# A change to a kernel

A Trainium2 kernel in raw Bass. Each change is traced through the code before it is run; then its result is given, and at the end why.

## The inputs

From the reference program:

~~~python
kernel_name = 'mk_adj_preln_d4_adj_r2_645b92'
~~~

The reference program's inputs, by name, type and shape:

~~~text
x: float32 [64, 128, 128]
adj: float32 [64, 128, 128]
L0_gnn_pool_p: float32 [128]
L0_gnn_W_ih: float32 [384, 128]
L0_gnn_W_hh: float32 [384, 128]
L0_gnn_b_ih: float32 [384]
L0_gnn_b_hh: float32 [384]
L0_gnn_W0: float32 [1, 128, 128]
L1_gnn_W_ioux: float32 [256, 128]
L1_gnn_b_ioux: float32 [256]
L1_gnn_W_iouh: float32 [256, 128]
L1_gnn_b_iouh: float32 [256]
L1_gnn_W_coux: float32 [128, 128]
L1_gnn_b_coux: float32 [128]
L1_gnn_W_couh: float32 [128, 128]
L1_gnn_b_couh: float32 [128]
L2_gnn_eps: float32 [1]
L2_gnn_W1: float32 [128, 256]
L2_gnn_b1: float32 [256]
L2_gnn_W2: float32 [256, 128]
L2_gnn_b2: float32 [128]
L3_gnn_W_rel: float32 [128, 128]
L3_gnn_b_rel: float32 [128]
L3_gnn_W_root: float32 [128, 128]
L3_gnn_ln_gamma: float32 [128]
L3_gnn_ln_beta: float32 [128]
~~~

## The kernel

This version passes the check below. Parts that the changes do not touch are left out, as marked.

~~~python
from contextlib import ExitStack
import concourse.bass as bass
from concourse import mybir
F32 = mybir.dt.float32
BF16 = mybir.dt.bfloat16
ALU = mybir.AluOpType
ACT = mybir.ActivationFunctionType
AX_X = mybir.AxisListType.X
P = 128
UN = 4
BLK = 8
GB = P // BLK
PRO = 24
RING = 2 * UN
SB = 4
LAG = 3
BAND = BLK + LAG - 1
LN_EPS = 1e-5
def need(eng, sem, count):
    if isinstance(count, int) and count <= 0:
        return
    eng.wait_ge(sem, count)
# ... lines 23 to 41 left out
def at(tile, t):
    if isinstance(t, int):
        return tile[:, t, :]
    return tile[:, bass.ds(t, 1), :].rearrange("p a d -> p (a d)")
def rows(tensor, t):
    if isinstance(t, int):
        return tensor[t, :, :]
    return tensor[bass.ds(t, 1), :, :].rearrange("a n m -> n (a m)")
def graph_layers(nc, d, out):
    x, adj = d["x"], d["adj"]
    T, N, D = x.shape
    NBLK = N // BLK
    NG = T // GB
    assert N == P and D == P and T * BLK == 512
    at_scr = nc.dram_tensor("at_scr", (T, N, N), F32, kind="Internal").ap()
    an_scr = nc.dram_tensor("an_scr", (T, N, N), F32, kind="Internal").ap()
    c_scr = nc.dram_tensor("c_scr", (N * BAND, T), F32, kind="Internal").ap()
    h_scr = nc.dram_tensor("h_scr", (N, T, D), F32, kind="Internal").ap()
    with ExitStack() as ctx:
        def sb(name, shape):
            return ctx.enter_context(nc.sbuf_tensor(name, shape, F32))
        def sem(name):
            return ctx.enter_context(nc.semaphore(name))
        banks = [ctx.enter_context(nc.psum_tensor(f"bank{i}", [P, 512], F32)) for i in range(8)]
        ident = sb("ident", [P, P])
# ... lines 67 to 87 left out
        x_res = sb("x_res", [P, T, D])
        xh = sb("xh", [P, 2, N, T])
        h_t, xpb = xh[:, 0, :, :], xh[:, 1, :, :]
        far_cols = NG * NG * NG * SB * BLK
        bdiag = sb("bdiag", [P, (SB + 1) * SB // 2 * T * BLK + 3 * far_cols])
        RUN = [(SB - e) * BLK for e in range(SB)]
        bd_near, o = [], 0
        for run in RUN:
            bd_near.append(bdiag[:, o:o + T * run].rearrange("p (g b i) -> p g b i", g=NG, b=GB))
            o += T * run
        bd_far = bdiag[:, o:o + 3 * far_cols].rearrange("p (c g b i) -> p c g b i", c=3, g=GB, b=SB)
        near_cols = o
        first = sb("first", [P, 52 * T])
        adj_s = first[:, 0:UN * N].rearrange("p (u n) -> p u n", u=UN)
        an_s = first[:, UN * N:2 * UN * N].rearrange("p (u n) -> p u n", u=UN)
        h_a = first[:, 2 * UN * N:3 * UN * N].rearrange("p (u n) -> p u n", u=UN)
# ... lines 104 to 126 left out
        h_b = sb("h_b", [P, UN, D])
# ... lines 128 to 147 left out
        r_ps, z_ps, n_ps = sem("r_gate_sum"), sem("z_gate_sum"), sem("n_gate_sum")
        r_done, z_done, n_done = sem("r_ready"), sem("z_ready"), sem("n_ready")
        hn_done, pre_done, zo_done, m_done, w_ready, omz_done = (sem("hn_scaled"), sem("n_input_ready"), sem("zw_ready"),
                                                       sem("omz_n_ready"), sem("w_ready"), sem("omz_ready"))
        wt_ps, wn_sb = sem("w_new_turned"), sem("w_new_copied")
        out_ps, x1_done = sem("layer0_product"), sem("x1_ready")
        mask_done = sem("adjn_masked")
        cleared = sem("block_diagonals_cleared")
        stB, mvB, rsB0, rsB = sem("stats_b"), sem("mean_var_b"), sem("var_eps_b"), sem("rstd_b")
        nmB, hB = sem("mean_rstd_b"), sem("h_b_ready")
        ht_ps, ht_sb = sem("h_b_turned"), sem("h_t_ready")
        bR, bZ, bN, bAT, bSB, bXA, bW, bO = banks
        def ring(w):
            return slots1[:, w % UN, 2 + w // UN, :]
        W_IH, W_HH, W_0, W_IX, W_IH1, W_CX, W_CH = 0, 3, 6, 7, 9, 11, 12
        def alone(eng):
# ... lines 164 to 177 stand in the diff
        h8 = slots1[:, :, :, :]
        cnt_of = [BLK - 1 - k + (BLK if k >= BLK - LAG else 0) for k in range(BLK)]
        cf_first = [sum(cnt_of[:k]) for k in range(BLK + 1)]
        def cf(k, i):
            o = (cf_first[k] + i) * T
            return first[:, o:o + T]
        coef = early[0:T, 0:N * BAND]
        CHUNKS = N * BAND // P
        cf_turned = wide[:, 0:CHUNKS, :]
        def h32(s):
            tile = early[:, 0:GB * P] if s == 0 else xpb[:, (s - 1) * SB * BLK:s * SB * BLK, :].rearrange("p n b -> p (n b)")
            return tile.rearrange("p (g d) -> p g d", d=P)
        def wide_rows(n):
            return max(0, min(cnt_of[n % BLK], N - 1 - n) - 1)
        def mults(n):
            return sum(1 for i in range(n + 1) if wide_rows(i) > 0)
        def state_and_next(n):
            h_n = xh[:, 0, n, :]
# ... lines 196 to 202 stand in the diff
        s_ctp, s_cts, s_cst = sem("coef_turned"), sem("coef_copied"), sem("coef_stored")
# ... lines 204 to 222 stand in the diff
            return min(SB * (e // SB) + SB, NBLK - 1)
        def group_nodes(e):
            return max(0, e * BLK - LAG), min(N, (e + 1) * BLK - LAG)
        def far_nodes(s):
            return max(0, s * SB * BLK - LAG), (s + 1) * SB * BLK - LAG
        taken = [0]
        slot_space = bdiag[:, :]
        def slots(width=1):
            first = taken[0]
            taken[0] += UN * width
            return slot_space[:, first * P:taken[0] * P].rearrange("p (u n) -> p u n", u=UN)
        st3 = sb("st3", [P, 3, UN, 6])
        mv3 = sb("mv3", [P, 3, UN, 2])
        rs3 = sb("rs3", [P, 3, UN, 3])
        ae_in, ac_in, ae_s = slots(), slots(), slots()
        x2_s, h2_s, agg_s, hid_s = slots(), slots(), slots(), slots(2)
# ... lines 239 to 264 left out
        def _(sp):
            sp.dma_start(x_res[:, 0:PRO, :], x[0:PRO, :, :].rearrange("t n d -> n t d")).then_inc(s_xload[0], 16)
            loads = [0]
            def w(dst, src):
                sp.dma_start(dst, src).then_inc(s_wload, 16)
                loads[0] += 1
            for i, name in ((W_IH, "L0_gnn_W_ih"), (W_HH, "L0_gnn_W_hh"), (W_IX, "L1_gnn_W_ioux"),
                            (W_IH1, "L1_gnn_W_iouh"), (W_CX, "L1_gnn_W_coux"), (W_CH, "L1_gnn_W_couh")):
                c = d[name].shape[0] // P
# ... lines 274 to 277 left out
            for name in ("L0_gnn_b_ih", "L0_gnn_b_hh", "L1_gnn_b_ioux", "L1_gnn_b_iouh", "L1_gnn_b_coux",
                         "L1_gnn_b_couh", "L2_gnn_b1", "L3_gnn_ln_gamma", "L3_gnn_ln_beta"):
                c = d[name].shape[0] // P
# ... lines 281 to 289 left out
            def load_late():
                for dst, src in ((w1[:, :, :], d["L2_gnn_W1"].rearrange("p (c k) -> p c k", c=2)),
# ... lines 292 to 296 left out
                    sp.dma_start(dst, src).then_inc(s_wload3, 16)
            def load_adj(t, q, u, w):
# ... lines 299 to 301 left out
                src = rows(adj, t)
                sp.dma_start(adj_s[:, u, :], src).then_inc(adj_in[u], 16)
            def store_at(t, q, u, w):
                need(sp, at_sb, t + 1)
                dst = rows(at_scr, t)
                sp.dma_start(dst, pa_s[:, u, 1, :]).then_inc(at_out[u], 16)
            def store_adjn(t, q, u, w):
                need(sp, adjn_done, t + 1)
                dst = rows(an_scr, t)
                sp.dma_start(dst, an_s[:, u, :]).then_inc(s_anout[u], 16)
# ... lines 312 to 314 left out
            band = bass.AP(an_scr.tensor, 1, [[N * N, T], [N + 1, N - 1], [1, BAND]])
            sp.wait_ge(s_wt_sb, 5)
            sp.dma_start(coef[:, 0:(N - 1) * BAND].rearrange("b (n i) -> b n i", i=BAND), band).then_inc(s_cts, 16)
            def load_near(e):
                if e % SB == 0 and e > 0:
                    sp.wait_ge(s_acc, e)
                n0, n1 = group_nodes(e)
                run = (near_last(e) - e) * BLK
                for b in range(GB):
                    src = bass.AP(an_scr.tensor, b * NG * N * N + n0 * N + (e + 1) * BLK,
                                  [[N, n1 - n0], [N * N, NG], [1, run]])
                    sp.dma_start(bd_near[e % SB][b:(n1 - n0) * GB:GB, :, b, 0:run], src).then_inc(s_near[e % 2], 16)
            def load_coef_row(m, k):
                n = m * BLK + k
                rows_ = min(cnt_of[k], N - 1 - n)
                src = bass.AP(c_scr.tensor, n * BAND * T, [[0, P], [1, rows_ * T]])
                sp.dma_start(first[:, cf_first[k] * T:(cf_first[k] + rows_) * T], src).then_inc(s_cf[k], 16)
            def store_states(e, count):
                n0, n1 = group_nodes(e)
                sp.wait_ge(s_ta, count)
                sp.dma_start(h_scr[n0:n1, :, :].rearrange("k (b g) d -> (k b) (g d)", g=NG),
                             h8[0:(n1 - n0) * GB, e % SB, :, :].rearrange("p g d -> p (g d)")).then_inc(s_hscr, 16)
            sp.wait_ge(s_cts, 17)
# ... lines 338 to 346 left out
                sp.wait_ge(at_out[u], 16 * (T // UN))
            for m in range(NBLK):
                if 0 < m < NBLK - 1:
                    load_near(m)
                for k in range(BLK):
                    n = m * BLK + k
                    if m < NBLK - 1:
                        sp.wait_ge(s_p2, mults(n))
                        if (m + 1) * BLK + k < N - 1:
                            load_coef_row(m + 1, k)
                    if k == BLK - LAG:
                        store_states(m, m + 1)
                        if m in (SB - 1, 2 * SB - 1, 3 * SB - 1):
                            s = m // SB
                            n0, n1 = far_nodes(s)
# ... lines 362 to 370 stand in the diff
                src = rows(at_scr, t)
                sp.dma_start(ae_in[:, u, :], src).then_inc(in_ld[u], 16)
            def load_x(t, q, u, w):
                need(sp, q_x2, t - UN + 1)
                sp.dma_start(h_in[:, u, :], h_scr[:, t, :] if isinstance(t, int) else
                             h_scr[:, bass.ds(t, 1), :].rearrange("n a d -> n (a d)")).then_inc(in_ld[u], 16)
            def load_ac(t, q, u, w):
                need(sp, q_cvp, t - UN + 1)
                src = rows(at_scr, t)
                sp.dma_start(ac_in[:, u, :], src).then_inc(ac_ld[u], 16)
            def store_out(t, q, u, w):
                need(sp, q_o, t + 1)
                dst = rows(out, t)
                sp.dma_start(dst, o_s[:, u, :]).then_inc(o_st[u], 16)
            sp.wait_ge(s_hscr, 16 * (NBLK + 1))
            sp.wait_ge(s_job_read, len(JOBS))
            sp.wait_ge(s_acc, NBLK - 1)
# ... lines 388 to 391 left out
        def _(pool):
# ... lines 393 to 395 left out
            g.memset(ident[:, :], 0.0).then_inc(s_const, 1)
            g.memset(below[:, :], 1.0).then_inc(s_const, 1)
            pool.wait_ge(s_const, 4)
            g.affine_select(out=ident[:, :], in_=ident[:, :], compare_op=ALU.not_equal, fill=1.0, base=0,
# ... lines 400 to 425 left out
                    alone(pool)
                g.affine_select(out=ring(w), in_=an_s[:, u, :], compare_op=ALU.is_ge, fill=0.0, base=0,
                                pattern=[[-1, P]], channel_multiplier=1).then_inc(mask_done, 1)
            def one_minus_z(t, q, u, w):
                need(pool, m_done, t)
                need(pool, z_done, t + 1)
                if not isinstance(t, int):
                    alone(pool)
                g.tensor_scalar(omz_s[:, :], z_s[:, :], -1.0, 1.0, ALU.mult, ALU.add).then_inc(omz_done, 1)
            def gate_z(t, q, u, w):
                need(pool, w_ready, t + 1)
                g.tensor_tensor(zw_s[:, :], z_s[:, :], w_s[:, u % 2, :], ALU.mult).then_inc(zo_done, 1)
            pipeline(pool, T, [(8, one_minus_z), (8, gate_z), (2, rstd(mv_a, rsA0, mvA, rsA, rs_a)),
                               (11, rstd(mv_b, rsB0, mvB, rsB, rs_b, hB)), (7, mask_adj)])
            def load_far(s, window, done):
# ... lines 441 to 452 stand in the diff
            pool.wait_ge(s_job_read, 4)
            load_far(0, 3, s_far[0])
            pool.wait_ge(s_job_read, 8)
            load_far(1, 3, s_far[0])
            pool.wait_ge(s_job_read, 12)
            load_far(2, 3, s_far[1])
            pool.wait_ge(s_setp, 5)
            def adj_eps(t, q, u, w):
                need(pool, q_agp, t - UN + 1)
                need(pool, in_ld[u], 32 * (q + 1))
                g.tensor_tensor(ae_s[:, u, :], ae_in[:, u, :], eye_eps[:, :], ALU.add).then_inc(q_ae, 1)
            def x2b(t, q, u, w):
                need(pool, q_x2, t + 1)
                if not isinstance(t, int):
                    alone(pool)
# ... lines 468 to 472 left out
        def _(act):
            a = nc.scalar
            a.preload_act_table_set("sigmoid_and_others")
            for c in range(4):
                n = min(4, 13 - 4 * c)
                act.wait_ge(s_wt_ps, c + 1)
                a.activation(w_t[:, 4 * c:4 * c + n, :], banks[c][:, 0:n * P], ACT.Copy).then_inc(s_wt_sb, 1)
            a.activation(bcol[:, :], banks[3][:, P:P + 16], ACT.Copy).then_inc(s_wt_sb, 1)
            act.wait_ge(s_wt_sb, 5)
            a.activation(w_s[:, 0, :], w_t[:, W_0, :], ACT.Copy).then_inc(w_ready, 1)
            act.wait_ge(s_setp, 3)
            act.wait_ge(s_rpn, 1)
            def sig_r(t, q, u, w):
                need(act, r_ps, t + 1)
                need(act, hn_done, t)
                a.activation(r_s[:, :], bR[:, 0:P], ACT.Sigmoid, bias=bias[:, 0:1]).then_inc(r_done, 1)
            def sig_z(t, q, u, w):
                need(act, z_ps, t + 1)
                need(act, zo_done, t)
                a.activation(z_s[:, :], bZ[:, 0:P], ACT.Sigmoid,
# ... lines 493 to 497 left out
            def copy_at(t, q, u, w):
# ... lines 499 to 501 left out
                a.activation(pa_s[:, u, 1, :], bAT[:, 0:P], ACT.Copy).then_inc(at_sb, 1)
            def relu_a(t, q, u, w):
                need(act, xa_ps, t - UN + 1)
                need(act, nmA, q * 2 + u // 2 + 1)
                a.activation(h_a[:, u, :], at(x_res, t), ACT.Relu, bias=rs_a[:, u, 2:3],
                             scale=rs_a[:, u, 1:2]).then_inc(hA, 1)
            def tanh_score(t, q, u, w):
                need(act, pick_done, t - UN + 1)
                need(act, sc_done, t + 1)
                a.activation(th[:, u, :], score[:, u, :], ACT.Tanh, scale=rpn[:, 0:1]).then_inc(th_done, 1)
            def copy_xa(t, q, u, w):
                need(act, out_ps, t - UN + 1)
                need(act, xa_ps, t + 1)
                a.activation(xa_s[:, u, :], bXA[:, 0:2 * P], ACT.Copy).then_inc(xa_sb, 1)
            def copy_wn(t, q, u, w):
                need(act, out_ps, t - 1)
                need(act, wt_ps, t + 1)
                a.activation(wn_s[:, u % 2, :], bW[:, 0:P], ACT.Copy).then_inc(wn_sb, 1)
            def relu_b(t, q, u, w):
                need(act, ht_ps, t - UN + 1)
                need(act, nmB, q * 2 + u // 2 + 1)
                a.activation(h_b[:, u, :], at(x_res, t), ACT.Relu, bias=rs_b[:, u, 2:3],
                             scale=rs_b[:, u, 1:2]).then_inc(hB, 1)
            def copy_ht(t, q, u, w):
                need(act, wt_ps, min(t + 6, T) if isinstance(t, int) else t + 6)
                need(act, ht_ps, t + 1)
                if isinstance(t, int):
                    dst = xh[:, :, :, t:t + 1]
                else:
                    alone(act)
                    dst = xh[:, :, :, bass.ds(t, 1)]
                a.activation(dst, bW[:, P:3 * P].rearrange("p (c n a) -> p c n a", c=2, a=1),
                             ACT.Copy).then_inc(ht_sb, 1)
            pipeline(act, T, [(8, sig_r), (8, sig_z), (5, tanh_score), (8, tanh_n), (3, copy_at), (6, copy_xa),
                              (9, copy_wn), (4, relu_a), (13, relu_b), (14, copy_ht)])
            def gates(n):
                col = n % BLK * T
                need(act, s_rx, n)
                act.wait_ge(s_r2p, n + 1)
                a.activation(rg[:, :], bR[:, col:col + T], ACT.Sigmoid, bias=bias[:, 2:3]).then_inc(s_r2, 1)
                need(act, s_zx, n)
                act.wait_ge(s_z2p, n + 1)
# ... lines 544 to 550 stand in the diff
                need(act, s_hscr, 16 * (e - SB + 1))
                need(act, s_acc, SB * (e // SB) if e < NBLK else 0)
                act.wait_ge(s_tp, e + 1)
                a.activation(h8[0:(n1 - n0) * GB, e % SB, :, :], bank_tr[0:(n1 - n0) * GB, :].rearrange(
                    "p (g d) -> p g d", d=P), ACT.Copy).then_inc(s_ta, 1)
            for n in range(N):
                m, k = n // BLK, n % BLK
                gates(n)
                act.wait_ge(s_c2p, n + 1)
# ... lines 560 to 576 stand in the diff
                need(act, q_nm[0], q * 2 + u // 2 + 1)
                a.activation(h2_s[:, u, :], x2_s[:, u, :], ACT.Relu, bias=rs3[:, 0, u, 2:3],
                             scale=rs3[:, 0, u, 1:2]).then_inc(q_h2, 1)
            def copy_agg(t, q, u, w):
                need(act, q_hip, (t - UN + 1) // 2 if isinstance(t, int) else 2 * q + (u // 2) - 1)
                need(act, q_agp, t + 1)
                a.activation(agg_s[:, u, :], (banks[0], banks[7])[u % 2][:, 0:P], ACT.Copy).then_inc(q_ags, 1)
            def hidden(t, q, u, w):
                if u % 2 == 0:
                    return
                need(act, q_w2p, t - UN + 1)
                need(act, q_hip, q * 2 + u // 2 + 1)
                for c in range(2):
                    a.activation(hid_s[:, u // 2, c, :], banks[1][:, 2 * c * P:2 * (c + 1) * P], ACT.Relu,
                                 bias=bcol[:, 12 + c:13 + c]).then_inc(q_his, 1)
            def relu3(t, q, u, w):
# ... lines 593 to 595 left out
                a.activation(h3_s[:, u, :], x3_s[:, u, :], ACT.Relu, bias=rs3[:, 1, u, 2:3],
                             scale=rs3[:, 1, u, 1:2]).then_inc(q_h3, 1)
            def norm_h3(t, q, u, w):
                need(act, q_n3p, t - UN + 1)
                need(act, q_nm[2], q * 2 + u // 2 + 1)
                a.activation(n3_s[:, u, :], h3_s[:, u, :], ACT.Identity, bias=rs3[:, 2, u, 2:3],
                             scale=rs3[:, 2, u, 1:2]).then_inc(q_n3, 1)
            def turn_g(t, q, u, w):
                need(act, q_cvp, t - UN + 1)
                need(act, q_n3p, t + 1)
                a.activation(g3_s[:, u, :], banks[3][:, 0:P], ACT.Identity, bias=bcol[:, 15:16],
                             scale=bcol[:, 14:15]).then_inc(q_g3, 1)
            def copy_y1(t, q, u, w):
                need(act, q_cvp, t - UN + 1)
                need(act, q_y1p, t + 1)
                a.activation(y1_s[:, u, :], banks[4 + u % 2][:, 0:P], ACT.Copy).then_inc(q_y1, 1)
# ... lines 612 to 614 left out
        def _(dve):
# ... lines 616 to 618 left out
            v.scalar_tensor_tensor(out=junk[:, 0, :], in0=p_bc[:, :], scalar=1.0, in1=p_bc[:, :], op0=ALU.mult,
                                   op1=ALU.mult, accum_out=pn2[:, :]).then_inc(s_setp, 1)
# ... lines 621 to 625 left out
            v.tensor_scalar(bias[:, 5:6], bias[:, 3:4], -1.0, None, ALU.mult).then_inc(s_setp, 1)
            dve.wait_ge(s_const, 7)
            def spread_of(src, st, st_sem):
                def step(t, q, u, w):
                    v.bn_stats(st[:, u, :], src(t, u)).then_inc(st_sem, 1)
# ... lines 631 to 639 left out
            def mean_rstd(mv, rs, rs_sem, h_sem, out_sem):
                def step(t, q, u, w):
# ... lines 642 to 646 left out
                    v.scalar_tensor_tensor(out=rs[:, two, 2:3], in0=mv[:, two, 0:1], scalar=-1.0, in1=rs[:, two, 1:2],
                                           op0=ALU.mult, op1=ALU.mult).then_inc(out_sem, 1)
                return step
            def score_a(t, q, u, w):
                need(dve, hA, t + 1)
                v.scalar_tensor_tensor(out=junk[:, 0, :], in0=h_a[:, u, :], scalar=1.0, in1=p_bc[:, :], op0=ALU.mult,
                                       op1=ALU.mult, accum_out=score[:, u, :]).then_inc(sc_done, 1)
            def stats_a(t, q, u, w):
                if isinstance(t, int):
                    dve.wait_ge(s_xload[t >= PRO], 16 if t < PRO else 16 * X_LOADS)
                elif not xload[0]:
# ... lines 658 to 669 left out
            def sum4(t, q, u, w):
                need(dve, dv, t * 3 + 2)
                v.tensor_scalar(dsum[:, u, 3:4], dsum[:, u, 0:1], 0.0, dsum[:, u, 2:3], ALU.not_equal,
                                ALU.mult).then_inc(dv, 1)
            def rank1(t, q, u, w):
                need(dve, sb_ps, t + 1)
                v.tensor_scalar(junk[:, 1, :], bSB[:, 0:P], score[:, u, :], 0.0, ALU.is_gt, ALU.add,
                                accum_out=cnt[:, u, 0:1])
            def rank1b(t, q, u, w):
                v.scalar_tensor_tensor(out=junk[:, 2, :], in0=bSB[:, 0:P], scalar=score[:, u, :], in1=below[:, :],
                                       op0=ALU.is_equal, op1=ALU.mult, accum_out=cnt[:, u, 1:2]).then_inc(rk, 1)
            def scale_adj(t, q, u, w):
                need(dve, s_anout[u], 16 * q)
                need(dve, mask_done, t - UN + 1)
                v.tensor_tensor(an_s[:, u, :], adj_s[:, u, :], bSB[:, P:2 * P], ALU.mult).then_inc(adjn_done, 1)
# ... lines 685 to 687 left out
            def rank3(t, q, u, w):
# ... lines 689 to 691 left out
                v.tensor_scalar(pa_s[:, u, 0, :], iota[:, :], cnt[:, u, 2:3], th[:, u, :], ALU.is_equal,
                                ALU.mult).then_inc(pick_done, 1)
            def gate_n(t, q, u, w):
                need(dve, n_ps, t + 1)
                need(dve, r_done, t + 1)
                v.scalar_tensor_tensor(out=hn_s[:, :], in0=bN[:, P:2 * P],
                                       scalar=bcol[:, 5:6], in1=r_s[:, :],
                                       op0=ALU.add, op1=ALU.mult).then_inc(hn_done, 1)
# ... lines 700 to 703 left out
            def new_w(t, q, u, w):
                need(dve, omz_done, t + 1)
                need(dve, n_done, t + 1)
                v.tensor_tensor(m_s[:, :], omz_s[:, :], n_s[:, :], ALU.mult).then_inc(m_done, 1)
# ... lines 708 to 712 left out
            def x1(t, q, u, w):
                need(dve, out_ps, t + 1)
                v.tensor_tensor(at(x_res, t), at(x_res, t), bO[:, 0:P], ALU.add).then_inc(x1_done, 1)
            def stats_b(t, q, u, w):
                need(dve, x1_done, t + 1)
                if not isinstance(t, int):
                    alone(dve)
                spread_of(lambda t, u: at(x_res, t), st_b, stB)(t, q, u, w)
            pipeline(dve, T, [(8, gate_n), (4, sum2), (8, gate_n2), (5, rank1), (5, rank1b), (8, new_w),
                              (3, mean_rstd(mv_a, rs_a, rsA, hA, nmA)), (4, sum3),
                              (12, mean_rstd(mv_b, rs_b, rsB, hB, nmB)), (8, new_w2),
                              (5, scale_adj), (5, rank2), (10, x1), (1, stats_a), (4, sum4), (5, rank3),
                              (10, stats_b), (1, aggregate(st_a, mv_a, stA, mvA)), (4, score_a), (3, row_sum),
                              (10, aggregate(st_b, mv_b, stB, mvB))])
            dve.wait_ge(s_ctp, 1)
# ... lines 728 to 739 stand in the diff
                dve.wait_ge(s_r2, n + 1)
# ... lines 741 to 777 stand in the diff
                if wide_rows(n):
                    more = wide_rows(n)
                    dve.wait_ge(s_h, n + 1)
                    need(dve, s_wide, adds[0])
                    o = (cf_first[k] + 1) * T
# ... lines 783 to 788 stand in the diff
            v.tensor_scalar(eye_eps[:, :], ident[:, :], eps1[:, 0:1], None, ALU.mult).then_inc(s_setp, 1)
            def x2(t, q, u, w):
                need(dve, q_x2b, t - UN + 1)
                need(dve, q_h2, t - UN + 1)
                need(dve, in_ld[u], 32 * (q + 1))
                v.tensor_tensor(x2_s[:, u, :], at(x_res, t), h_in[:, u, :], ALU.add).then_inc(q_x2, 1)
            def x3(t, q, u, w):
                need(dve, q_x3h, t - UN + 1)
                need(dve, q_h3, t - UN + 1)
                need(dve, q_x2b, t + 1)
                need(dve, q_w2p, t + 1)
                v.tensor_tensor(x3_s[:, u, :], at(x_res, t), (banks[2], banks[6])[u % 2][:, 0:P],
                                ALU.add).then_inc(q_x3, 1)
            def spread3(i, src, ready):
                def step(t, q, u, w):
                    need(dve, ready, t + 1)
                    v.bn_stats(st3[:, i, u, :], src[:, u, :]).then_inc(q_st[i], 1)
# ... lines 806 to 827 left out
        def _(pe):
# ... lines 829 to 831 left out
            for i in range(13):
                ins = turn(banks[i // 4][:, (i % 4) * P:(i % 4 + 1) * P], w_nat[:, i, :], ident[:, :])
                if i % 4 == 3:
                    ins.then_inc(s_wt_ps, 1)
            turn(banks[3][:, P:P + 16], b_nat[:, :], ident[0:16, 0:16]).then_inc(s_wt_ps, 1)
            pe.wait_ge(s_wt_sb, 5)
            def add(out_, l, r, start=False):
                return mm(out_, l, r, start=start, stop=True, skip_group_check=True)
            def turn_adj(t, q, u, w):
                need(pe, at_sb, t)
                need(pe, adj_in[u], 16 * (q + 1))
                turn(bAT[:, 0:P], adj_s[:, u, :], ident[:, :]).then_inc(at_ps, 1)
            def spread(t, q, u, w):
# ... lines 845 to 847 left out
                turn(bSB[:, 0:P], score[:, u, :].to_broadcast([P, P]), ident[:, :])
                turn(bSB[:, P:2 * P], dsum[:, u, 3:4].to_broadcast([P, P]), ident[:, :]).then_inc(sb_ps, 1)
            def pick_rows(t, q, u, w):
# ... lines 851 to 854 left out
                mm(bXA[:, 0:2 * P], h_a[:, u, :], pa_s[:, u, :, :].rearrange("p c n -> p (c n)"),
                   start=True, stop=True).then_inc(xa_ps, 1)
            def gru_in(t, q, u, w):
                need(pe, xa_sb, t + 1)
                for bank, done, w in ((bR, r_done, W_IH), (bZ, z_done, W_IH + 1), (bN, pre_done, W_IH + 2)):
                    need(pe, done, t)
                    add(bank[:, 0:P], w_t[:, w, :], xa_s[:, u, 0:P], True)
            def gru_state(t, q, u, w):
# ... lines 863 to 865 left out
                add(bZ[:, 0:P], w_t[:, W_HH + 1, :], w_s[:, u % 2, :]).then_inc(z_ps, 1)
            def turn_w(t, q, u, w):
# ... lines 868 to 870 left out
                turn(bW[:, 0:P], w_s[:, (u + 1) % 2, :], ident[:, :]).then_inc(wt_ps, 1)
            def layer0(t, q, u, w):
                need(pe, x1_done, t)
                need(pe, wn_sb, t + 1)
                mm(bO[:, 0:P], xa_s[:, u, P:2 * P], wn_s[:, u % 2, :], start=True, stop=True).then_inc(out_ps, 1)
            def turn_h(t, q, u, w):
# ... lines 877 to 880 left out
                turn(bW[:, P:2 * P], h_b[:, u, :], ident[:, :])
                mm(bW[:, 2 * P:3 * P], h_b[:, u, :], ring(w), start=True, stop=True).then_inc(ht_ps, 1)
            def coef_turns(t, q, u, w):
                if isinstance(t, int) and t == T - 1:
                    pe.wait_ge(s_cts, 16)
# ... lines 886 to 888 left out
                    for c in range(CHUNKS):
                        bank = (bAT, bSB)[c // 8]
                        ins = turn(bank[:, c % 8 * T:(c % 8 + 1) * T], coef[:, c * P:(c + 1) * P], ident[0:T, 0:T])
                    ins.then_inc(s_ctp, 1)
            pipeline(pe, T, [(8, gru_state), (10, layer0), (6, pick_rows), (5, spread), (14, turn_h), (9, turn_w),
                             (3, turn_adj), (7, gru_in), (13, coef_turns)])
            def own(bank, w, m, j):
                n0 = m * BLK + 2 * j
                add(bank[:, 2 * j * T:(2 * j + 2) * T], w_t[:, w, :], h_t[:, n0:n0 + 2, :].rearrange("p n b -> p (n b)"),
                    j == 0)
            def turn_group(e):
                n0, n1 = group_nodes(e)
                pe.wait_ge(s_h, n1)
                need(pe, s_ta, e)
                for gg in range(NG):
                    ins = turn(bank_tr[0:(n1 - n0) * GB, gg * P:(gg + 1) * P], states[:, n0 * T + gg:n1 * T:NG],
                               ident[:, :])
                ins.then_inc(s_tp, 1)
            def near(e, target, groups):
                n0, n1 = group_nodes(e)
# ... lines 909 to 944 stand in the diff
            pe.wait_ge(x1_done, T)
            pe.wait_ge(z_done, T)
            pe.wait_ge(pre_done, T)
            own(bR, W_IX, 0, 0)
            own(bZ, W_IX + 1, 0, 0)
            add(bR[:, 0:T], w_t[:, W_IH1, :], xpb[:, 0, :]).then_inc(s_r2p, 1)
            add(bZ[:, 0:T], w_t[:, W_IH1 + 1, :], xpb[:, 0, :]).then_inc(s_z2p, 1)
            for n in range(N):
                m, k = n // BLK, n % BLK
                goes_on = m < NBLK - 1
                if k < BLK // 2:
                    need(pe, s_hc, n)
                    own(bN, W_CX, m, k)
# ... lines 958 to 965 stand in the diff
                pe.wait_ge(s_rx, n + 1)
                add(bN[:, k * T:(k + 1) * T], w_t[:, W_CH, :], rx[:, :]).then_inc(s_c2p, 1)
                if n == N - 1:
                    break
                if k == BLK - 1:
# ... lines 971 to 987 stand in the diff
                if k in (1, 3, 5, 7):
                    pe.wait_ge(s_omz, n + 1)
                    own(bZ, W_IX + 1, *((m, k // 2 + 1) if k < BLK - 1 else (m + 1, 0)))
                pe.wait_ge(s_xa, nxt)
                add(r_col, w_t[:, W_IH1, :], xp_a)
                pe.wait_ge(s_p1, nxt)
                add(r_col, w_t[:, W_IH1, :], p1).then_inc(s_r2p, 1)
                pe.wait_ge(s_h, nxt)
                add(z_col, w_t[:, W_IH1 + 1, :], xpb[:, nxt, :]).then_inc(s_z2p, 1)
            turn_group(NBLK)
            pe.wait_ge(s_ta, NBLK + 1)
            pe.wait_ge(s_hc, N)
            pe.wait_ge(s_wload3, 16 * NW3)
            def aggregate(t, q, u, w):
                need(pe, q_ags, t - 1)
# ... lines 1003 to 1014 left out
            def mlp_out(t, q, u, w):
# ... lines 1016 to 1018 left out
                col = slice((u % 2) * P, (u % 2 + 1) * P)
                mm(bank[:, 0:P], hid_s[:, u // 2, 0, col], w2[:, 0, :], start=True, stop=False)
                mm(bank[:, 0:P], hid_s[:, u // 2, 1, col], w2[:, 1, :], start=False, stop=True).then_inc(q_w2p, 1)
            def turn_n3(t, q, u, w):
                need(pe, q_g3, t)
                need(pe, q_n3, t + 1)
                turn(banks[3][:, 0:P], n3_s[:, u, :], ident[:, :]).then_inc(q_n3p, 1)
# ... lines 1026 to 1039 left out
def kernel(**inputs):
# ... lines 1041 to 1046 left out
    for name in _INS:
        a = _np.ascontiguousarray(inputs[name])
        arrays[f"in_{name}_dram"] = a
        dram[name] = nc.dram_tensor(f"in_{name}_dram", a.shape, _mybir.dt.from_np(a.dtype), kind="ExternalInput").ap()
    out = nc.dram_tensor("out_0_dram", inputs["x"].shape, _mybir.dt.float32, kind="ExternalOutput").ap()
# ... lines 1052 to 1054 left out
~~~

## The check

Each version is built for the chip and then run in the instruction-level simulator with its race detector on. The run must end, and the outputs must be finite and agree with the reference within bounds. A version can fail by a data race, a semaphore race, a deadlock, NaN or inf, wrong values, a read of memory that it has not written, or a refusal by the build. The simulator fills memory that was never written with NaN and refuses most reads of bytes that still belong to an earlier tile.

## Change 1, to the kernel above

~~~diff
--- before.py
+++ after.py
@@ -164,14 +164,11 @@
             eng.sem_inc(s_alone, 1)
         rg = sb("rg", [P, T])
         zg = sb("zg", [P, T])
-        omz = sb("omz", [P, T])
         hc = sb("hc", [P, T])
         rx = sb("rx", [P, T])
-        c_zx = sb("c_zx", [P, T])
-        c_omz = sb("c_omz", [P, T])
-        known = sb("known", [P, 2, T])
+        terms = sb("terms", [P, 5, T])
+        omz, zx, c_omz, c_zx, xp_a = (terms[:, i, :] for i in range(5))
         fresh = sb("fresh", [P, 2, T])
-        zx, xp_a = known[:, 0, :], known[:, 1, :]
         t1, p1 = fresh[:, 0, :], fresh[:, 1, :]
         wide = sb("wide", [P, 2 * BLK + 1, T])
         p2, p2_far = wide[:, 0:BLK + 1, :], wide[:, BLK + 1:2 * BLK + 1, :]
@@ -196,7 +193,7 @@
             return bass.AP(h_n.tensor, h_n.offset, [h_n.ap[0], [(N + 1) * T, 2], [1, T]])
         s_r2p, s_z2p, s_c2p = sem("r2_sum"), sem("z2_sum"), sem("c2_sum")
         s_r2, s_z2, s_omz, s_hc = sem("r2_ready"), sem("z2_ready"), sem("omz2_ready"), sem("hc_ready")
-        s_rx, s_zx, s_czx, s_comz = sem("rx_ready"), sem("zx_ready"), sem("c_zx_ready"), sem("c_omz_ready")
+        s_rx, s_zx, s_cc = sem("rx_ready"), sem("zx_ready"), sem("c_terms_ready")
         s_xa, s_p1, s_t1, s_h = sem("xp_known_part"), sem("p1_ready"), sem("t1_ready"), sem("h_and_next_xp_ready")
         s_p2, s_wide = sem("p2_ready"), sem("wide_added")
         s_cf = [sem(f"coef_row{k}") for k in range(BLK)]
@@ -204,19 +201,19 @@
         s_near = [sem(f"near_adj{e}") for e in range(2)]
         s_far = [sem("far_adj"), sem("far_adj_last")]
         s_tp, s_ta = sem("states_turned"), sem("states_copied")
-        s_acc, s_base = sem("block_sum"), sem("block_sum_copied")
-        s_job, s_job_read = sem("far_sum"), sem("far_sum_copied")
+        s_acc, s_acc_read = sem("near_sum"), sem("near_sum_added")
+        s_job, s_job_read = sem("far_sum"), sem("far_sum_added")
         s_hscr, s_h32 = sem("states_stored"), sem("states_loaded")
         states = h_t.rearrange("p n b -> p (n b)")
-        bank_acc, bank_tr, bank_job = bAT, bXA, bW
+        acc_banks, bank_tr, job_banks = (bAT, bSB), bXA, (bW, bO)
         JOBS = ((4, 1, 1, (0,), 1, 0), (4, 2, 1, (0,), 1, 1), (4, 3, 1, (0,), 1, 2), (4, 4, 1, (0,), 1, 3),
-                (5, 1, 2, (0,), 2, 0), (5, 3, 2, (0,), 2, 1), (6, 1, 2, (0,), 2, 2), (7, 2, 2, (0,), 2, 3),
+                (5, 1, 1, (0,), 2, 0), (5, 3, 1, (0,), 2, 1), (6, 2, 2, (0,), 2, 2), (7, 2, 2, (0,), 2, 3),
                 (8, 1, 1, (1,), 2, 0), (8, 2, 1, (1,), 2, 1), (8, 3, 1, (1,), 2, 2), (8, 4, 1, (1,), 2, 3),
-                (9, 1, 4, (0, 1), 3, 0), (10, 1, 4, (0, 1), 3, 1), (11, 0, 2, (0, 1), 3, 2), (11, 2, 3, (0, 1), 3, 3),
+                (9, 1, 2, (0, 1), 3, 0), (9, 3, 2, (0, 1), 3, 1), (10, 1, 4, (0, 1), 3, 2), (11, 1, 4, (0, 1), 3, 3),
                 (12, 1, 1, (2,), 3, 0), (12, 2, 1, (2,), 3, 1), (12, 3, 1, (2,), 3, 2), (12, 4, 1, (2,), 3, 3))
         FAR_SLOT = {(0, 1): 0, (0, 2): 1, (1, 2): 2, (0, 3): 0, (1, 3): 1, (2, 3): 2}
-        def jobs_before(m):
-            return sum(1 for job in JOBS if job[0] < m)
+        def even_rows(count):
+            return ((0, count),) if count % GB == 0 else ((0, count // GB * GB), (count // GB * GB, count))
         def far_width(window):
             return min(SB * BLK, N - (SB * window + 1) * BLK)
         def near_last(e):
@@ -362,9 +359,9 @@
                             sp.wait_ge(s_hscr, 16 * (m + 1))
                             sp.wait_ge(s_zx, s * SB * BLK)
                             sp.wait_ge(out_ps, T)
-                            src = bass.AP(h_scr.tensor, n0 * T * D, [[T * D, n1 - n0], [GB * D, SB], [1, GB * D]])
-                            sp.dma_start(h32(s)[0:(n1 - n0) * SB, :, :].rearrange("p g d -> p (g d)"), src).then_inc(
-                                s_h32, 16)
+                            for p0, p1 in even_rows((n1 - n0) * SB):
+                                src = bass.AP(h_scr.tensor, n0 * T * D + p0 * GB * D, [[GB * D, p1 - p0], [1, GB * D]])
+                                sp.dma_start(h32(s)[p0:p1, :, :].rearrange("p g d -> p (g d)"), src).then_inc(s_h32, 16)
             store_states(NBLK, NBLK + 1)
             def load_ae(t, q, u, w):
                 need(sp, q_ae, t - UN + 1)
@@ -441,12 +438,14 @@
                 n0, n1 = far_nodes(s)
                 slot, width = FAR_SLOT[s, window], far_width(window)
                 for b in range(SB):
-                    src = bass.AP(an_scr.tensor, b * GB * N * N + n0 * N + (SB * window + 1) * BLK,
-                                  [[N, n1 - n0], [N * N, GB], [1, width]])
-                    g.dma_start(bd_far[b:(n1 - n0) * SB:SB, slot, :, b, 0:width], src).then_inc(done, 16)
+                    for r0, r1 in even_rows(n1 - n0):
+                        src = bass.AP(an_scr.tensor, b * GB * N * N + (n0 + r0) * N + (SB * window + 1) * BLK,
+                                      [[N, r1 - r0], [N * N, GB], [1, width]])
+                        g.dma_start(bd_far[b + r0 * SB:r1 * SB:SB, slot, :, b, 0:width], src).then_inc(done, 16)
             pool.wait_ge(cleared, 2)
             for u in range(UN):
                 pool.wait_ge(s_anout[u], 16 * (T // UN))
+            pool.wait_ge(s_cf[BLK - 1], 16)
             load_far(0, 1, s_far[0])
             load_far(0, 2, s_far[0])
             load_far(1, 2, s_far[0])
@@ -544,7 +543,7 @@
                 a.activation(zg[:, :], bZ[:, col:col + T], ACT.Sigmoid,
                              bias=bias[:, 3:4]).then_inc(s_z2, 1)
                 need(act, s_t1, n)
-                a.activation(omz[:, :], bZ[:, col:col + T], ACT.Sigmoid, scale=-1.0,
+                a.activation(omz, bZ[:, col:col + T], ACT.Sigmoid, scale=-1.0,
                              bias=bias[:, 5:6]).then_inc(s_omz, 1)
             def copy_states(e):
                 n0, n1 = group_nodes(e)
@@ -560,17 +559,6 @@
                 a.activation(hc[:, :], bN[:, k * T:(k + 1) * T], ACT.Tanh, bias=bias[:, 4:5]).then_inc(s_hc, 1)
                 if k == BLK - LAG:
                     copy_states(m)
-                if k == BLK - 2 and m < NBLK - 1:
-                    act.wait_ge(s_acc, m + 1)
-                    a.activation(xpb[:, n + 2:n + 2 + BLK, :], bank_acc[:, :].rearrange("p (i b) -> p i b", b=T),
-                                 ACT.Copy).then_inc(s_base, 1)
-                for item, (m0, k0, parts, sources, window, quarter) in enumerate(JOBS):
-                    if (m0, k0 + parts - 1) == (m, k):
-                        first_node, width = (SB * window + 1) * BLK, far_width(window)
-                        act.wait_ge(s_job, item + 1)
-                        a.activation(xpb[:, first_node:first_node + width, quarter:T:SB],
-                                     bank_job[:, 0:width * GB].rearrange("p (n b) -> p n b", b=GB),
-                                     ACT.Copy).then_inc(s_job_read, 1)
             copy_states(NBLK)
             def relu2(t, q, u, w):
                 need(act, q_agp, t - UN + 1)
@@ -728,12 +716,24 @@
             v.tensor_copy(cf_turned[:, 0:8, :], bAT[:, :].rearrange("p (c b) -> p c b", b=T))
             v.tensor_copy(cf_turned[:, 8:CHUNKS, :], bSB[:, 0:(CHUNKS - 8) * T].rearrange("p (c b) -> p c b", b=T)).then_inc(
                 s_cts, 1)
-            adds = [0]
-            def add_wide(to, rows_):
-                count = rows_.shape[1]
+            adds, added = [0], [0]
+            def add_rows(to, rows_, done, count):
+                n1 = to + rows_.shape[1]
+                need(dve, done, count[0])
+                v.tensor_tensor(xpb[:, to:n1, :], xpb[:, to:n1, :], rows_, ALU.add).then_inc(done, 1)
+                count[0] += 1
+            def add_wide(n):
+                dve.wait_ge(s_p2, mults(n))
+                if n % BLK in (0, 1, BLK - 1):
+                    need(dve, s_acc_read, added[0])
+                tile = p2_far if n % BLK == BLK - 2 else p2
+                add_rows(n + 2, tile[:, 0:wide_rows(n), :], s_wide, adds)
+            def add_near(m, first_row, last_row):
+                if first_row == 0:
+                    dve.wait_ge(s_acc, m)
                 need(dve, s_wide, adds[0])
-                v.tensor_tensor(xpb[:, to:to + count, :], xpb[:, to:to + count, :], rows_, ALU.add).then_inc(s_wide, 1)
-                adds[0] += 1
+                add_rows(m * BLK + first_row, acc_banks[m % 2][:, first_row * T:(last_row + 1) * T].rearrange(
+                    "p (i b) -> p i b", b=T), s_acc_read, added)
             for n in range(N):
                 m, k = n // BLK, n % BLK
                 x_n = xpb[:, n, :]
@@ -741,37 +741,32 @@
                 need(dve, s_h, n)
                 v.tensor_tensor(rx[:, :], rg[:, :], x_n, ALU.mult).then_inc(s_rx, 1)
                 if n > 0 and wide_rows(n - 1):
-                    dve.wait_ge(s_p2, mults(n - 1))
-                    if k == BLK - LAG + 1:
-                        add_wide(n + 1, p2[:, 0:1, :])
-                    elif k == BLK - 1:
-                        dve.wait_ge(s_base, m + 1)
-                        add_wide(n + 1, p2_far[:, :, :])
-                    else:
-                        add_wide(n + 1, p2[:, 0:wide_rows(n - 1), :])
+                    add_wide(n - 1)
                 dve.wait_ge(s_z2, n + 1)
                 v.tensor_tensor(zx, zg[:, :], x_n, ALU.mult).then_inc(s_zx, 1)
+                if k == BLK - 1 and n < N - 1:
+                    add_near(m + 1, 0, 1)
                 if n < N - 1:
                     dve.wait_ge(s_cf[k], 16 * (m + 1))
+                    dve.wait_ge(s_omz, n + 1)
                     dve.wait_ge(s_zx, n + 1)
-                    v.tensor_tensor(c_zx[:, :], cf(k, 0), zx, ALU.mult).then_inc(s_czx, 1)
-                    dve.wait_ge(s_omz, n + 1)
-                    v.tensor_tensor(c_omz[:, :], cf(k, 0), omz[:, :], ALU.mult).then_inc(s_comz, 1)
-                    dve.wait_ge(s_czx, n + 1)
+                    v.tensor_tensor(terms[:, 2:4, :], first[:, cf_first[k] * T:(cf_first[k] + 1) * T].rearrange(
+                        "p (a b) -> p a b", a=1).to_broadcast([P, 2, T]), terms[:, 0:2, :], ALU.mult).then_inc(s_cc, 1)
+                    dve.wait_ge(s_cc, n + 1)
                     need(dve, s_wide, adds[0])
-                    v.tensor_tensor(xp_a, xpb[:, n + 1, :], c_zx[:, :], ALU.add).then_inc(s_xa, 1)
+                    need(dve, s_acc_read, added[0])
+                    v.tensor_tensor(xp_a, xpb[:, n + 1, :], c_zx, ALU.add).then_inc(s_xa, 1)
                     dve.wait_ge(s_hc, n + 1)
-                    dve.wait_ge(s_comz, n + 1)
-                    v.tensor_tensor(p1, c_omz[:, :], hc[:, :], ALU.mult).then_inc(s_p1, 1)
-                    v.tensor_tensor(t1, omz[:, :], hc[:, :], ALU.mult).then_inc(s_t1, 1)
+                    v.tensor_tensor(p1, c_omz, hc[:, :], ALU.mult).then_inc(s_p1, 1)
+                    v.tensor_tensor(t1, omz, hc[:, :], ALU.mult).then_inc(s_t1, 1)
                     dve.wait_ge(s_xa, n + 1)
                     dve.wait_ge(s_p1, n + 1)
                     dve.wait_ge(s_t1, n + 1)
-                    v.tensor_tensor(state_and_next(n), known[:, :, :], fresh[:, :, :], ALU.add).then_inc(s_h, 1)
+                    v.tensor_tensor(state_and_next(n), terms[:, 1:5:3, :], fresh[:, :, :], ALU.add).then_inc(s_h, 1)
                 else:
                     dve.wait_ge(s_omz, n + 1)
                     dve.wait_ge(s_hc, n + 1)
-                    v.tensor_tensor(t1, omz[:, :], hc[:, :], ALU.mult).then_inc(s_t1, 1)
+                    v.tensor_tensor(t1, omz, hc[:, :], ALU.mult).then_inc(s_t1, 1)
                     dve.wait_ge(s_zx, n + 1)
                     dve.wait_ge(s_t1, n + 1)
                     v.tensor_tensor(h_t[:, n, :], t1, zx, ALU.add).then_inc(s_h, 1)
@@ -783,6 +778,18 @@
                     to = p2_far if k == BLK - 2 else p2
                     v.tensor_tensor(to[:, 0:more, :], first[:, o:o + more * T].rearrange("p (i b) -> p i b", b=T),
                                     h_t[:, n:n + 1, :].to_broadcast([P, more, T]), ALU.mult).then_inc(s_p2, 1)
+                if m > 0 and k == 0:
+                    add_near(m, 2, 4)
+                if m > 0 and k == 1:
+                    add_near(m, 5, 7)
+                for item, (m0, k0, parts, sources, window, quarter) in enumerate(JOBS):
+                    if (m0, k0 + parts - 1) == (m, k):
+                        first_node, width = (SB * window + 1) * BLK, far_width(window)
+                        dst = xpb[:, first_node:first_node + width, quarter:T:SB]
+                        dve.wait_ge(s_job, item + 1)
+                        need(dve, s_job_read, item)
+                        v.tensor_tensor(dst, dst, job_banks[item % 2][:, 0:width * GB].rearrange("p (n b) -> p n b", b=GB),
+                                        ALU.add).then_inc(s_job_read, 1)
             dve.wait_ge(s_wload3, 16 * NW3)
             v.tensor_scalar(eps1[:, :], eps1[:, :], 1.0, None, ALU.add).then_inc(s_setp, 1)
             dve.wait_ge(s_setp, 4)
@@ -909,36 +916,33 @@
                 kk = (n1 - n0) * GB
                 cols = slice((target - e - 1) * BLK, (target - e) * BLK)
                 for gg in groups:
-                    add(bank_acc[:, :].rearrange("p (i b g) -> p g b i", g=NG, i=BLK)[:, gg, :, :], h8[0:kk, e % SB, gg, :],
-                        bd_near[e % SB][0:kk, gg, :, cols])
-            def open_block(target):
-                need(pe, s_base, target - 1)
-                need(pe, s_job_read, jobs_before(SB * ((target - 1) // SB)) + (4 if target > SB else 0))
-                if target == 1:
-                    pe.wait_ge(s_ctp, 1)
-                    pe.wait_ge(s_cts, 17)
-                n0 = target * BLK
-                add(bank_acc[:, :], ident[:, :], xpb[:, n0:n0 + BLK, :].rearrange("p n b -> p (n b)"), True)
+                    opens = e == (target - 1) // SB * SB and gg == 0
+                    if opens:
+                        need(pe, s_acc_read, 3 * (target - 2))
+                    if opens and target < 3:
+                        pe.wait_ge(s_cts, 17)
+                    ins = add(acc_banks[target % 2][:, :].rearrange("p (i b g) -> p g b i", g=NG, i=BLK)[:, gg, :, :],
+                              h8[0:kk, e % SB, gg, :], bd_near[e % SB][0:kk, gg, :, cols], opens)
+                return ins
             def far(m, k):
                 for item, (m0, k0, parts, sources, window, quarter) in enumerate(JOBS):
                     if m == m0 and k0 <= k < k0 + parts:
-                        width, first_node = far_width(window), (SB * window + 1) * BLK
+                        width = far_width(window)
                         products = [(s, i) for s in sources for i in range(SB)]
                         part = k - k0
                         if part == 0:
-                            need(pe, s_job_read, item)
-                            pe.wait_ge(s_far[0], 16 * SB * (5 if window == 3 else 3))
+                            need(pe, s_job_read, item - 1)
+                            pe.wait_ge(s_far[0], 16 * SB * (7 if window == 3 else 4))
                             if 2 in sources:
                                 pe.wait_ge(s_far[1], 16 * SB)
-                            pe.wait_ge(s_h32, 16 * (max(sources) + 1))
-                            add(bank_job[:, 0:width * GB], ident[:, :], xpb[:, first_node:first_node + width, quarter:T:SB],
-                                True)
+                            pe.wait_ge(s_h32, 16 * (max(sources) + 2))
                         for s, i in products[part * len(products) // parts:(part + 1) * len(products) // parts]:
                             n0, n1 = far_nodes(s)
                             kk = (n1 - n0) * SB
-                            ins = add(bank_job[:, 0:width * GB].rearrange("p (n b i) -> p i b n", b=SB, i=SB)[:, i, :, :],
-                                      h32(s)[0:kk, quarter + SB * i, :],
-                                      bd_far[0:kk, FAR_SLOT[s, window], quarter + SB * i, :, 0:width])
+                            ins = add(job_banks[item % 2][:, 0:width * GB].rearrange(
+                                "p (n b i) -> p i b n", b=SB, i=SB)[:, i, :, :], h32(s)[0:kk, quarter + SB * i, :],
+                                bd_far[0:kk, FAR_SLOT[s, window], quarter + SB * i, :, 0:width],
+                                (s, i) == products[0])
                         if part == parts - 1:
                             ins.then_inc(s_job, 1)
             pe.wait_ge(ht_sb, T)
@@ -958,8 +962,6 @@
                 if k == BLK - LAG:
                     turn_group(m)
                 if k == BLK - 2 and goes_on:
-                    if m % SB == 0:
-                        open_block(m + 1)
                     pe.wait_ge(s_ta, m + 1)
                     pe.wait_ge(s_near[m % 2], 16 * GB * (m // 2 + 1))
                     near(m, m + 1, (0, 1))
@@ -971,17 +973,13 @@
                     own(bR, W_IX, m + 1, 0)
                 elif k in (0, 2, 4):
                     own(bR, W_IX, m, k // 2 + 1)
-                if k == 0 and goes_on and m % SB > 0:
-                    open_block(m + 1)
                 if 1 <= k < BLK - LAG and goes_on:
                     early = [(e, gg) for e in range(m - m % SB, m) for gg in range(NG)]
                     for e, gg in early[3 * (k - 1):3 * k]:
                         near(e, m + 1, (gg,))
                 far(m, k)
                 if k == BLK - 2 and goes_on:
-                    near(m, m + 1, (2, 3))
-                    pe.wait_ge(s_p2, mults(n - 1))
-                    add(bank_acc[:, :], ident[:, :], p2[:, 1:BLK + 1, :].rearrange("p i b -> p (i b)")).then_inc(s_acc, 1)
+                    near(m, m + 1, (2, 3)).then_inc(s_acc, 1)
                 nxt = n + 1
                 col = nxt % BLK * T
                 r_col, z_col = bR[:, col:col + T], bZ[:, col:col + T]
~~~

### Trace

1. The diff, in order.
 - Tiles: `omz`, `zx`, `c_omz`, `c_zx`, `xp_a` become rows 0 to 4 of `terms`.
 - Semaphores: `s_cc` replaces `s_czx` and `s_comz`; `s_acc_read` replaces `s_base`.
 - Banks: near sums alternate bAT/bSB; far sums alternate bW/bO. `JOBS` is reshuffled and `even_rows` is added.
 - SP: the `h32` load is cut by `even_rows`.
 - Pool: `load_far` is cut by `even_rows`, with a new wait on `s_cf[7]`.
 - ACT: the output AP of omz changes; copies of the near and far sums are removed.
 - DVE: `add_wide`, `add_near`, job adds and the fused coefficient product.
 - PE: `near` opens its own bank, `open_block` goes, `far` gets new counts for `s_far` and `s_h32`, and the p2 add goes.

2. Sizes. T*BLK = 512 gives T = 64 and N = 128, so NBLK = 16, GB = 16, NG = 4, BAND = 10. `cnt_of` = 7,6,5,4,3,10,9,8, so wide rows are 6,5,4,3,2,9,8,7.

3. `terms`. Does `terms[:, 1:5:3, :]` pick the right rows? It picks 1 and 4, zx and xp_a, against t1 and p1. The product writes rows 2:4 from rows 0:2, which is c_omz from omz and c_zx from zx. It waits on `s_omz` and `s_zx` at n+1, and its readers wait on `s_cc`. ACT rewrites omz after `s_t1` n; t1 is the last reader, issued after the product. PE reads xp_a before the product that raises `s_r2p`, and DVE reaches node n+1 through `s_r2`. Values and order hold.

4. Wide adds. For n at k = 6, `add_wide(n-1)` adds 9 rows from n+1, which are row 7 and the whole next block. p2 holds 9 rows and p2_far 8. The next write of p2 waits on `s_wide`, and PE no longer reads p2. Closed.

5. Near adds. At k = 7 rows 0:1 of block m+1 are added after `s_acc` >= m+1 and after all wide adds; at k = 0 rows 2 to 4, at k = 1 rows 5 to 7. Is xp_a ever short of a row? Node k = 7 reads row 0 after `s_acc_read`, k = 1 reads row 2, and k = 4 reads row 5, each already added. The wide adds for n%8 in (0, 1, 7) wait on `s_acc_read`, which covers each wide add that follows a near add.

6. Near banks. Target 1 uses bSB and target 2 uses bAT. Both held turned coefficients, read before `s_cts` reaches 17, and `target < 3` waits for that. Reopening a bank for target waits `3 * (target - 2)`: target 3 waits 3, the three adds of target 1. The opener is gg = 0 of e = (target-1)//4*4. For target 2, e = 0 comes from the `early` loop; for target 5, e = 4 is near's own call. Other gg columns overwrite where the opener cleared the bank's bits, as the Trainium skill's PSUM page says. The removed p2 add is replaced by step 4.

7. Job banks. Item i waits `s_job_read` >= i-1, so the item that used the same bank (i-2) has been read. bW is released by `ht_sb`, bO by `x1_done`. DVE adds into xpb strided by quarter, and each quarter is separate. Window 1 starts at node 40; its adds end at m = 4, k = 4, before the wide add at k = 6 touches node 40. Window 2 starts at node 72 and its items end at m = 8, k = 4, again in time. DVE reads one PSUM input each time, which is legal.

8. `h32`. s = 0 has nodes 0 to 29: 29*4 = 116 rows, cut into 0:112 and 112:116, two DMAs. s = 1 has (61-29)*4 = 128, one DMA; s = 2 one. Cumulative increments are 32, 48, 64, and `16 * (max(sources) + 2)` gives 32, 48, 64. Exact.

9. `load_far` with the same cut. s = 0 has 29 node rows: (0,16) and (16,29), two pieces. s = 1 and s = 2 have 32 rows, one piece each. With SB = 4 values of b:
 - (0,1): 8 DMAs, +128, total 128.
 - (0,2): 8 DMAs, total 256.
 - (1,2): 4 DMAs, total 320.
 - after `s_job_read` 4, (0,3): total 448.
 - after `s_job_read` 8, (1,3): total 512.
 The old waits were 3*64 and 5*64, the full totals for whole loads.

10. PE now waits `16 * SB * (7 if window == 3 else 4)`, that is 256 or 448. Do 256 cover what windows 1 and 2 read? Items 0 to 7 read (0,1) and (0,2), which total 256 if increments arrive in issue order. Items 8 to 11 at m = 8 read `FAR_SLOT[1, 2]` = 2, filled by the four (1,2) DMAs that bring the total from 256 to 320. The 256 does not include them.

11. Does another wait cover (1,2)? `s_far[1]` belongs to (2,3) only. `s_h32` is SP's load of states. Pool's waits on `s_job_read` say nothing about the completion of its (1,2) DMAs, and Pool never waits on `s_far`. No printed wait on PE before item 8 orders that write of bd_far slot 2. Increments from (0,3) can raise the semaphore, but PE's threshold stays 256. Nothing orders the pair.

12. Window 3: items 12 to 15 read (0,3) and (1,3). The wait of 448 stops where (0,3) ends, and the four (1,3) DMAs into slot 1 end at 512. The same gap occurs. The Trainium skill's DMA page says that only the full increment of a DMA means its data landed and that DMAs are not ordered through a shared engine.

13. Is this a semaphore race first? The 256 can be met by a mix of the 20 DMAs. But `copy_states` in the passing code waits `s_hscr` >= 16*(e-3) while later stores on the same semaphore may be in flight, and it passes. That kind of partial wait on one queue is apparently accepted, so the uncovered read is the stronger finding.

14. Weighing. The arithmetic and the bank turns of the rewrite hold. The far loads were cut in two for s = 0, adding 1 unit per s = 0 load: 3+2 = 5 and 5+3 = 8 units, against waits for 4 and 7. In time the data has probably landed, so the values would come out right. The PE read of bd_far slot 2 at item 8 remains unordered with Pool's DMA writes on every schedule. A data race is the forecast, with a semaphore race as the next candidate.

Verdict before the run: it fails with a data race (chance of passing: 6 in 100).

### Result

The version failed with a semaphore race.

~~~text
SemaphoreRace: PE (I-14122) waits for semaphore $195 far_adj >= 256, which can be met by Pool (I-1902) (incremented it to 16), Pool (I-1903) (incremented it to 32), Pool (I-1904) (incremented it to 48), Pool (I-1905) (incremented it to 64), Pool (I-1906) (incremented it to 80), Pool (I-1907) (incremented it to 96), Pool (I-1908) (incremented it to 112), Pool (I-1909) (incremented it to 128), Pool (I-1910) (incremented it to 144), Pool (I-1911) (incremented it to 160), Pool (I-1912) (incremented it to 176), Pool (I-1913) (incremented it to 192), Pool (I-1914) (incremented it to 208), Pool (I-1915) (incremented it to 224), Pool (I-1916) (incremented it to 240), Pool (I-1917) (incremented it to 256) and also by Pool (I-1906) (incremented it to 80), Pool (I-1907) (incremented it to 96), Pool (I-1908) (incremented it to 112), Pool (I-1909) (incremented it to 128), Pool (I-1910) (incremented i
~~~

## Trying a fix

Steps 9, 10 and 12 found this fault: PE's I-14122 asks `far_adj` for 256, the message's I-1902 to I-1917 being 16 of 20 DMAs. The cut second list starts at I-1906. Both waits must be full totals, 320 and 512: factors 5 and 8.

~~~diff
--- before.py
+++ after.py
@@ -933,5 +933,5 @@
                         if part == 0:
                             need(pe, s_job_read, item - 1)
-                            pe.wait_ge(s_far[0], 16 * SB * (7 if window == 3 else 4))
+                            pe.wait_ge(s_far[0], 16 * SB * (8 if window == 3 else 5))
                             if 2 in sources:
                                 pe.wait_ge(s_far[1], 16 * SB)
~~~

At 320 no subset of the first 20 DMAs suffices. Load (0,3) starts only after `s_job_read` 4, hence after item 0's wait, so later increments follow those counted. 512 is the final total, reached after `s_job_read` 8, before item 12 needs it, so no deadlock appears. `s_h32` already matches at 32, 48, 64, and `s_far[1]` at 64. The remaining risk is a second fault hidden in the rewritten sums; the recount found none. Chance of passing: 88 in 100.

The patched version passed the check.

The run confirms that 5 and 8 remove the reported race with no further fault; the two numbers were not tested apart, and the patched version was not run on a chip. The patch cures the fault and keeps the split loads; PE gives up starting before the last four loads of each total. In "no subset of the first 20 DMAs suffices" a proper subset is meant: all 20 together make 320. The words "before item 12 needs it" are not guaranteed: the (1,3) loads are issued only after `s_job_read` 8, and PE may wait for them. They need only items 0 to 7, so that wait makes no deadlock.

## Why change 1 failed

The deciding rule is the semaphore race check's: where DMAs raise the semaphore and the wait is not already settled, an increment that the wait does not count must be ordered after that wait or after the counted increments. Before the change the waits for 192 and 320 were the full totals of whole loads. A chip could be harmed too: the Trainium skill's DMA page says that DMAs in flight on one semaphore can fill a count before an earlier one has landed. No run of this kernel shows such damage.

The trace in hindsight. Steps 9 and 10 had the arithmetic, and step 10 even wrote "if increments arrive in issue order". Step 13 then set the semaphore race aside because `copy_states` waits on `s_hscr` for `16 * (e - SB + 1)`. That comparison was not traced. Step 14 and the verdict therefore put a data race first and the semaphore race second, and the run reported the semaphore race.

For e = 4, 8 and 12 the wait is already settled. SP waits `16 * (m + 1)` at m = 3, 7, 11 before the `h32` load, PE waits for that load through `s_h32` in items 0, 8 and 16, and ACT follows PE through `s_c2p`. The values needed for e = 5 to 7, 9 to 11 and 13 to 15 are covered the same way. For e = 16 the wait is 208 and only 192 is settled by those lines; why that passes is not shown, so it cannot excuse Pool's loads.

Step 11 said that (0,3) can raise the semaphore, which is true by item 8. It plays no part before item 0, because those loads wait for `s_job_read` 4.

The uncovered reads of (1,2) and (1,3) in steps 10 to 12 follow from the code, though the message does not report them; the patched version's waits cover both.

To carry over. When a load is split into more DMAs on one semaphore, recount the total issued before each wait. A threshold below that total is a semaphore race where the wait is not already settled and nothing orders the remaining increments after the wait or after the counted ones. Settle that before asking which data is uncovered.
